# A change to a kernel

A Trainium2 kernel in Tile for eight cores. Each change is traced through the code before it is run; then its result is given, and at the end why.

## The inputs

From the reference program:

~~~python
kernel_name = 'mk_recurrent_d1_jaxref_r4_9e49bf'
~~~

The reference program's inputs, by name, type and shape, before any split over the cores:

~~~text
L0_attn_hidden_states: bfloat16 [4, 512, 512]
L0_attn_slope_rate: bfloat16 [16, 1, 1]
L0_attn_w_qkv: bfloat16 [6144, 512]
L0_attn_w_gate: bfloat16 [2048, 512]
L0_attn_w_out: bfloat16 [512, 2048]
L0_attn_norm_w: bfloat16 [2048]
L0_ffn_router_weight: bfloat16 [64, 512]
L0_ffn_router_bias: bfloat16 [64]
L0_ffn_expert_bias: bfloat16 [64, 512]
~~~

## The kernel

This version passes the check below.

~~~python
import concourse.bass as bass
import concourse.tile as tile
from concourse import mybir
from concourse.libnrt import (
    PhysicalAddress,
    get_dma_mask_from_physical,
    logical_to_physical_core_id,
)
from concourse.masks import make_identity
BF = mybir.dt.bfloat16
F32 = mybir.dt.float32
ACT = mybir.ActivationFunctionType
ALU = mybir.AluOpType
AX = mybir.AxisListType
POOL = mybir.EngineType.Pool
NH = 8
NT = 4
LN_EPS = 1e-5
RMS_EPS = 1e-6
def input_shard_spec():
    return {
        "L0_attn_hidden_states": (("core_a", "core_b"), None, None),
        "L0_attn_slope_rate": ("hbm", None, None),
        "L0_attn_w_qkv": ("hbm", None),
        "L0_attn_w_gate": ("hbm", None),
                "L0_attn_norm_w": ("hbm",),
            }
def _target(arm, rank):
    lg = arm.logical
    phys = logical_to_physical_core_id(
        lg - lg % 8 + rank, arm.node_id_4, trn_type="TRN2"
    )
    pa = PhysicalAddress.from_phys(phys)
    return pa, get_dma_mask_from_physical(arm.pa.phys, phys)
def kernel(tc, ins, outs):
    nc = tc.nc
    x = ins["L0_attn_hidden_states"]
    slope = ins["L0_attn_slope_rate"]
    wqkv = ins["L0_attn_w_qkv"]
    wgate = ins["L0_attn_w_gate"]
    wout = ins["L0_attn_w_out"]
    normw = ins["L0_attn_norm_w"]
    rw = ins["L0_ffn_router_weight"]
    rb = ins["L0_ffn_router_bias"]
    eb = ins["L0_ffn_expert_bias"]
    out = outs[0]
    with (
        tc.sbuf_pool(name="const", bufs=1) as cp,
        tc.sbuf_pool(name="work", bufs=2) as wp,
        tc.psum_pool(name="ps", bufs=1) as pp,
        tc.manual_schedule(),
    ):
        _body(tc, cp, wp, pp, x, slope, wqkv, wgate, wout, normw, rw, rb, eb, out)
def _body(tc, cp, wp, pp, x, slope, wqkv, wgate, wout, normw, rw, rb, eb, out):
    nc = tc.nc
    xt = cp.tile([128, NT, 512], BF, name="xt")
    slf = cp.tile([128, 8], F32, name="slf")
    nc.gpsimd.dma_start(
        out=slf[:], in_=slope.rearrange("h a b -> (a b) h").to_broadcast([128, 8])
    )
    for t in range(NT):
        eng = (nc.sync, nc.scalar)[t % 2]
        eng.dma_start(out=xt[:, t, :], in_=x[0, t * 128 : (t + 1) * 128, :])
    wq = cp.tile([128, NH, 4, 384], BF, name="wq")
    wg = cp.tile([128, 4, 1024], BF, name="wg")
    wo = cp.tile([128, 2 * NH, 512], BF, name="wo")
    rwt = cp.tile([128, 4, 64], BF, name="rwt")
    rwl = cp.tile([96, 512], BF, name="rwl")
    rbt = cp.tile([128, 64], BF, name="rbt")
    ebt = cp.tile([128, 512], BF, name="ebt")
    def load_head(h):
        nc.sync.dma_start(
            out=wq[:, h, :, :], in_=wqkv[h * 384 : (h + 1) * 384, :], transpose=True
        )
    def load_g(a, b):
        nc.sync.dma_start(
            out=wg[:, :, a * 128 : b * 128],
            in_=wgate[a * 128 : b * 128, :],
            transpose=True,
        )
    for h in range(2):
        nc.sync.dma_start(
            out=wq[:, h, :, 256:384],
            in_=wqkv[h * 384 + 256 : h * 384 + 384, :],
            transpose=True,
        )
    def load_qk(h):
        nc.sync.dma_start(
            out=wq[:, h, :, 0:256],
            in_=wqkv[h * 384 : h * 384 + 256, :],
            transpose=True,
        )
    load_qk(0)
    load_g(0, 2)
    load_qk(1)
    load_head(2)
    load_g(2, 4)
    load_head(3)
    load_head(4)
    wo_src = []
    def load_wo(a):
        if a == 0:
            hb = nc.sync.partition_id() & 1
            wo_src.append(nc.sync.snap(hb * 1024))
            wo_src.append(nc.sync.snap(1024 - hb * 1024))
        nc.sync.dma_start(
            out=wo[:, a * 8 : a * 8 + 8, :],
            in_=wout[:, bass.ds(wo_src[a], 1024)],
            transpose=True,
        )
    def load_after(h):
        if h == 1:
            load_g(4, 8)
            load_head(5)
        if h == 2:
            load_head(6)
            load_head(7)
        if h in (3, 4):
            load_wo(h - 3)
    warm = cp.tile([128, 512], BF, name="warm")
    nc.vector.memset(warm[:], 0.0)
    ident = cp.tile([128, 128], BF, name="ident")
    make_identity(nc, ident[:])
    ones_col = cp.tile([128, 1], BF, name="ones_col")
    nc.vector.memset(ones_col[:], 1.0)
    wb = cp.tile([128, 2, 64], BF, name="wb")
    mhalf = cp.tile([128, 4], F32, name="mhalf")
    nc.vector.memset(mhalf[:], -0.5)
    dist = cp.tile([128, 256], F32, name="dist")
    nc.gpsimd.iota(
        dist[:, 0:128],
        pattern=[[-1, 128]],
        base=0,
        channel_multiplier=1,
        allow_small_or_imprecise_dtypes=True,
    )
    nc.gpsimd.iota(
        dist[:, 128:256],
        pattern=[[-1, 128]],
        base=-1,
        channel_multiplier=0,
        allow_small_or_imprecise_dtypes=True,
    )
    kdd = cp.tile([128, 1], F32, name="kdd")
    nc.vector.tensor_copy(kdd[:], dist[:, 127:128])
    nc.vector.tensor_scalar_min(dist[:, 0:128], dist[:, 0:128], 0.0)
    primed = cp.tile([128, 1], F32, name="primed")
    nc.scalar.activation(primed[:], mhalf[:, 0:1], ACT.Exp)
    nc.gpsimd.dma_start(out=rwl[0:64, :], in_=rw[:, :])
    nc.gpsimd.dma_start(
        out=rwl[64:72, 0:128], in_=normw.rearrange("(h e) -> h e", e=128)
    )
    ps_warm = pp.tile([128, 512], F32, name="ps_warm", tag="sc", bufs=3)
    for i in range(9):
        if i == 5:
            pid_pe = nc.tensor.snap(nc.tensor.partition_id() & 1)
            own_pe = nc.tensor.snap(pid_pe * 256)
        nc.tensor.matmul(
            ps_warm[:], lhsT=warm[:, 0:128], rhs=warm[:], start=True, stop=True
        )
    st = cp.tile([128, NT, 6], F32, name="st")
    mv = cp.tile([128, NT, 2], F32, name="mv")
    rstd = cp.tile([128, NT], F32, name="rstd")
    ve = cp.tile([128, NT], F32, name="ve")
    xn = cp.tile([128, NT, 512], BF, name="xn")
    xnt = cp.tile([128, 4, 512], BF, name="xnt")
    mk = cp.tile([128, NH, 256], BF, name="mk")
    l128 = cp.tile([128, 8], F32, name="l128")
    kdec = cp.tile([128, 8], F32, name="kdec")
    nwh = cp.tile([128, 8], F32, name="nwh")
    def stats(t):
        nc.vector.bn_stats(out=st[:, t, :], in_=xt[:, t, :])
    def aggr(t):
        nc.vector.bn_aggr(out=mv[:, t, :], in_=st[:, t, :])
    def root(t):
        if t == 1:
            nc.gpsimd.tensor_scalar(
                ve[:, 1:2], vs1[:], 1.0 / 512, LN_EPS, op0=ALU.mult, op1=ALU.add
            )
        else:
            nc.vector.tensor_scalar(
                ve[:, t : t + 1], mv[:, t, 1:2], LN_EPS, None, op0=ALU.add
            )
        nc.gpsimd.tensor_tensor(
            out=rstd[:, t : t + 1],
            in0=ve[:, t : t + 1],
            in1=mhalf[:, 0:1],
            op=ALU.pow,
        )
    nm1 = cp.tile([128, 1], F32, name="nm1")
    vs1 = cp.tile([128, 1], F32, name="vs1")
    junk = cp.tile([128, 512], BF, name="junk")
    def stats_act():
        nc.scalar.activation(
            junk[:], xt[:, 1, :], ACT.Copy, scale=-1.0 / 512, accum_out=nm1[:]
        )
        nc.scalar.activation(
            junk[:], xt[:, 1, :], ACT.Square, bias=nm1[:], accum_out=vs1[:]
        )
    def apply(t):
        nc.vector.tensor_scalar(
            xn[:, t, :],
            xt[:, t, :],
            nm1[:] if t == 1 else mv[:, t, 0:1],
            rstd[:, t : t + 1],
            op0=ALU.add if t == 1 else ALU.subtract,
            op1=ALU.mult,
        )
    def trans(t):
        ps_x = pp.tile([128, 4, 128], BF, name="ps_x", tag="proj", bufs=3)
        for k in range(4):
            nc.tensor.transpose(
                ps_x[:, k, :], xn[:, t, k * 128 : (k + 1) * 128], ident[:]
            )
        return ps_x
    def evac(t, ps_x):
        if t >= 2:
            nc.vector.tensor_copy(xnt[:, :, t * 128 : (t + 1) * 128], ps_x[:])
        else:
            nc.scalar.copy(xnt[:, :, t * 128 : (t + 1) * 128], ps_x[:])
    def mk_exp(h):
        nc.scalar.activation(
            mk[:, h, 0:256], dist[:], ACT.Exp, scale=slf[:, h : h + 1]
        )
    def mk_fix(h):
        nc.gpsimd.affine_select(
            out=mk[:, h, 0:128],
            in_=mk[:, h, 0:128],
            pattern=[[1, 128]],
            compare_op=ALU.is_ge,
            fill=0.0,
            base=0,
            channel_multiplier=-1,
        )
    vv = cp.tile([128, NT, NH, 128], BF, name="vv")
    qT = cp.tile([128, NH, 512], BF, name="qT")
    kT = cp.tile([128, NH, 512], BF, name="kT")
    gw = cp.tile([128, NH, 512], BF, name="gw")
    hT = cp.tile([128, 2, 6, 256], BF, name="hT")
    hL = cp.tile([128, 2, 2, 256], BF, name="hL")
    sq = cp.tile([128, NH, 512], BF, name="sq")
    def v_part(ps, p, u, i):
        t = 2 * u + i
        for k in range(4):
            nc.tensor.matmul(
                ps[:, i, :, :],
                lhsT=xnt[:, k, t * 128 : (t + 1) * 128],
                rhs=wq[:, 2 * p : 2 * p + 2, k, 256:384],
                start=(k == 0),
                stop=(k == 3),
            )
    def v_tile(tag="proj"):
        return pp.tile([128, 2, 2, 128], F32, name="ps_v", tag=tag, bufs=3)
    def v_head(h):
        ps = pp.tile([128, NT, 128], F32, name="ps_v", tag="proj", bufs=3)
        for t in range(NT):
            for k in range(4):
                nc.tensor.matmul(
                    ps[:, t, :],
                    lhsT=xnt[:, k, t * 128 : (t + 1) * 128],
                    rhs=wq[:, h, k, 256:384],
                    start=(k == 0),
                    stop=(k == 3),
                )
        nc.scalar.activation(vv[:, :, h, :], ps[:], ACT.Silu)
    def v_act(p, u, ps):
        nc.scalar.activation(
            vv[:, 2 * u : 2 * u + 2, 2 * p : 2 * p + 2, :], ps[:], ACT.Silu
        )
    def proj(w):
        ps = pp.tile([128, 512], F32, name="ps_p", tag="proj", bufs=3)
        for k in range(4):
            nc.tensor.matmul(
                ps[:], lhsT=w(k), rhs=xnt[:, k, :], start=(k == 0), stop=(k == 3)
            )
        return ps
    def proj_k(h):
        ps = proj(lambda k: wq[:, h, k, 128:256])
        nc.scalar.activation(kT[:, h, :], ps[:], ACT.Silu)
    def proj_q(h):
        ps = proj(lambda k: wq[:, h, k, 0:128])
        nc.scalar.activation(qT[:, h, :], ps[:], ACT.Silu)
    def qk(h):
        proj_k(h)
        proj_q(h)
    def gate_mm(h):
        ps = proj(lambda k: wg[:, k, h * 128 : (h + 1) * 128])
        tg = wp.tile([128, 512], F32, name="tg")
        nc.scalar.activation(tg[:], ps[:], ACT.Tanh, scale=0.5)
        return tg
    def gate_w(h, tg):
        nc.vector.tensor_scalar(
            gw[:, h, :], tg[:], 1.0, nwh[:, h : h + 1], op0=ALU.add, op1=ALU.mult
        )
    def gate(h):
        gate_w(h, gate_mm(h))
    stats_act()
    mk_exp(0)
    stats(0)
    aggr(0)
    root(0)
    root(1)
    stats(2)
    xs = [None] * NT
    apply(0)
    xs[0] = trans(0)
    evac(0, xs[0])
    mk_exp(1)
    aggr(2)
    root(2)
    stats(3)
    aggr(3)
    root(3)
    ps_r = pp.tile([128, 4, 72], BF, name="ps_r", tag="misc", bufs=2)
    for k in range(4):
        n = 72 if k == 0 else 64
        nc.tensor.transpose(
            ps_r[:, k, 0:n],
            rwl[0:n, k * 128 : (k + 1) * 128],
            ident[0:n, 0:n],
        )
    v0 = v_tile("sc")
    v_part(v0, 0, 0, 0)
    for t in (1, 2, 3):
        apply(t)
        xs[t] = trans(t)
        if t == 1:
            evac(1, xs[1])
    evac(2, xs[2])
    evac(3, xs[3])
    v_part(v0, 0, 0, 1)
    v1 = v_tile("sc")
    v_part(v1, 0, 1, 0)
    v_part(v1, 0, 1, 1)
    nc.scalar.activation(l128[:], slf[:], ACT.Exp, scale=-128.0)
    nc.scalar.activation(kdec[:], slf[:], ACT.Exp, scale=kdd[:])
    mk_exp(2)
    nc.vector.tensor_copy(rwt[:], ps_r[:, :, 0:64])
    nc.vector.tensor_scalar(nwh[:], ps_r[:, 0, 64:72], 0.5, None, op0=ALU.mult)
    pid_v = nc.vector.snap(nc.vector.partition_id() & 1)
    own_v = nc.vector.snap(pid_v * 2)
    for h in range(3, NH):
        mk_exp(h)
    nc.gpsimd.dma_start(
        out=rbt[:], in_=rb.rearrange("(a e) -> a e", a=1).to_broadcast([128, 64])
    )
    for h in range(NH):
        mk_fix(h)
    for t in range(2):
        nc.gpsimd.dma_start(out=ebt[t * 64 : t * 64 + 64, :], in_=eb[:, :])
    qk(0)
    ps_l = pp.tile([128, 2, 64], F32, name="ps_l", tag="misc", bufs=2)
    for t in range(2):
        for k in range(4):
            nc.tensor.matmul(
                ps_l[:, t, :],
                lhsT=xnt[:, k, bass.ds(own_pe + t * 128, 128)],
                rhs=rwt[:, k, :],
                start=(k == 0),
                stop=(k == 3),
            )
    mx = cp.tile([128, 2], F32, name="mx")
    lg = cp.tile([128, 2, 64], F32, name="lg")
    for t in range(2):
        nc.vector.tensor_add(lg[:, t, :], ps_l[:, t, :], rbt[:])
    nc.vector.reduce_max(mx[:], lg[:], axis=AX.X)
    nc.vector.tensor_scalar(mx[:], mx[:], -0.5, None, op0=ALU.mult)
    th = cp.tile([128, 2, 64], F32, name="th")
    den = cp.tile([128, 2, 64], F32, name="den")
    ex = cp.tile([128, 2, 64], F32, name="ex")
    se = cp.tile([128, 2], F32, name="se")
    rs = cp.tile([128, 2], F32, name="rs")
    sw = cp.tile([128, 2], F32, name="sw")
    m8 = cp.tile([128, 2, 8], F32, name="m8")
    rest = cp.tile([128, 2, 64], F32, name="rest")
    wbt = cp.tile([128, 128], BF, name="wbt")
    gg = cp.tile([128, 2, 512], BF, name="gg")
    def router_tanh():
        for t in range(2):
            nc.scalar.activation(
                th[:, t, :],
                lg[:, t, :],
                ACT.Tanh,
                bias=mx[:, t : t + 1],
                scale=0.5,
            )
        nc.gpsimd.tensor_scalar(
            den[:], th[:], -1.0, 1.0, op0=ALU.mult, op1=ALU.add
        )
        nc.gpsimd.tensor_scalar(th[:], th[:], 1.0, None, op0=ALU.add)
    def router_exp():
        nc.vector.reciprocal(den[:], den[:])
    def router_sum():
        nc.vector.tensor_mul(ex[:], th[:], den[:])
        nc.vector.reduce_sum(se[:], ex[:], axis=AX.X)
    def router_topk():
        for t in range(2):
            nc.vector.max(out=m8[:, t, :], in_=ex[:, t, :])
            nc.vector.match_replace(
                out=rest[:, t, :],
                in_to_replace=m8[:, t, :],
                in_values=ex[:, t, :],
                imm_value=0.0,
            )
    def router_weights():
        nc.vector.reciprocal(rs[:], se[:])
        nc.vector.reduce_sum(sw[:], m8[:], axis=AX.X)
        nc.vector.tensor_mul(sw[:], sw[:], rs[:])
        nc.vector.tensor_sub(rest[:], ex[:], rest[:])
        for t in range(2):
            nc.vector.tensor_scalar(
                wb[:, t, :], rest[:, t, :], rs[:, t : t + 1], None, op0=ALU.mult
            )
    def router_tr():
        ps_w = pp.tile([128, 128], BF, name="ps_w", tag="misc", bufs=2)
        nc.tensor.transpose(ps_w[:], wb[:].rearrange("p a e -> p (a e)"), ident[:])
        nc.vector.tensor_copy(wbt[:], ps_w[:])
    def router_mm():
        ps_f = [
            pp.tile([128, 512], F32, name="ps_f", tag="misc", bufs=2) for _ in range(2)
        ]
        for t in range(2):
            nc.tensor.matmul(
                ps_f[t][:],
                lhsT=wbt[t * 64 : t * 64 + 64, :],
                rhs=ebt[t * 64 : t * 64 + 64, :],
                start=True,
                stop=True,
            )
        return ps_f
    def router_out(t, ps_f):
        fp = wp.tile([128, 512], F32, name="fp")
        nc.vector.scalar_tensor_tensor(
            fp[:],
            xn[:, bass.ds(own_v + t, 1), :].rearrange("p a f -> p (a f)"),
            sw[:, t : t + 1],
            ps_f[t][:],
            op0=ALU.mult,
            op1=ALU.add,
        )
        return fp
    def router_silu(t, fp):
        nc.scalar.activation(gg[:, t, :], fp[:], ACT.Silu)
    def ktr(h):
        ps = pp.tile([128, 3, 128], BF, name="ps_k", tag="sc", bufs=3)
        for j in range(3):
            nc.tensor.transpose(
                ps[:, j, :], kT[:, h, j * 128 : (j + 1) * 128], ident[:]
            )
        kd = wp.tile([128, 3, 128], BF, name="kd")
        nc.scalar.activation(kd[:], ps[:], ACT.Copy, scale=kdec[:, h : h + 1])
        return kd
    def ktd(h):
        kr = wp.tile([128, 3, 128], BF, name="kr")
        nc.sync.dma_start(out=kr[:], in_=kT[:, h, 0:384], transpose=True)
        load_after(h)
        return kr
    def kd_scale(h, kr):
        kd = wp.tile([128, 3, 128], BF, name="kds")
        nc.vector.tensor_scalar(kd[:], kr[:], kdec[:, h : h + 1], None, op0=ALU.mult)
        return kd
    def scores(h):
        qd = wp.tile([128, 3, 128], BF, name="qd")
        nc.vector.tensor_tensor(
            out=qd[:],
            in0=qT[:, h, 128:512].rearrange("p (a f) -> p a f", a=3),
            in1=mk[:, h : h + 1, 128:256].to_broadcast([128, 3, 128]),
            op=ALU.mult,
        )
        ps = pp.tile([128, 4, 128], F32, name="ps_a", tag="sc", bufs=3)
        for j in range(4):
            nc.tensor.matmul(
                ps[:, j, :],
                lhsT=kT[:, h, j * 128 : (j + 1) * 128],
                rhs=qT[:, h, j * 128 : (j + 1) * 128],
                start=True,
                stop=True,
            )
        pt = wp.tile([128, 4, 128], BF, name="pt")
        nc.vector.tensor_tensor(
            out=pt[:],
            in0=ps[:],
            in1=mk[:, h : h + 1, 0:128].to_broadcast([128, 4, 128]),
            op=ALU.mult,
        )
        return pt, qd
    def states(h, kd):
        ps = pp.tile([128, 3, 128], F32, name="ps_kv", tag="sc", bufs=3)
        for j in range(3):
            nc.tensor.matmul(
                ps[:, j, :], lhsT=kd[:, j, :], rhs=vv[:, j, h, :], start=True, stop=True
            )
        kv = wp.tile([128, 3, 128], BF, name="kv")
        nc.vector.tensor_copy(kv[:, 0, :], ps[:, 0, :])
        for j in (1, 2):
            nc.vector.scalar_tensor_tensor(
                kv[:, j, :],
                kv[:, j - 1, :],
                l128[:, h : h + 1],
                ps[:, j, :],
                op0=ALU.mult,
                op1=ALU.add,
            )
        return kv
    def mix(dst, h, blocks):
        pt, qd = pts[h]
        for j in blocks:
            nc.tensor.matmul(
                dst(j),
                lhsT=vv[:, j, h, :],
                rhs=pt[:, j, :],
                start=(j == blocks[0]),
                stop=(j == 0),
                skip_group_check=True,
            )
        for j in blocks:
            if j > 0:
                nc.tensor.matmul(
                    dst(j),
                    lhsT=kvs[h][:, j - 1, :],
                    rhs=qd[:, j - 1, :],
                    start=False,
                    stop=True,
                    skip_group_check=True,
                )
    def av_mm(h):
        ps = pp.tile([128, 512], F32, name="ps_o", tag="proj", bufs=3)
        mix(lambda j: ps[:, j * 128 : (j + 1) * 128], h, range(4))
        return ps
    def gated(h, ps):
        nc.vector.tensor_tensor(
            out=hT[:, :, h, :],
            in0=ps[:].rearrange("p (a f) -> p a f", a=2),
            in1=gw[:, h, :].rearrange("p (a f) -> p a f", a=2),
            op=ALU.mult,
        )
    def squared(h, ps):
        nc.scalar.activation(sq[:, h, :], ps[:], ACT.Square)
    def av(h):
        ps = av_mm(h)
        gated(h, ps)
        squared(h, ps)
    sqa = cp.tile([128, 512], F32, name="sqa")
    sqb = cp.tile([128, 512], BF, name="sqb")
    def add_sq(h):
        nc.gpsimd.tensor_tensor(
            out=sqb[:] if h == 6 else sqa[:],
            in0=sq[:, 0, :] if h == 1 else sqa[:],
            in1=sq[:, h, :],
            op=ALU.add,
        )
    def sums(ps_ss, src, first):
        for t in range(NT):
            nc.tensor.matmul(
                ps_ss[:, t : t + 1],
                lhsT=src[:, t * 128 : (t + 1) * 128],
                rhs=ones_col[:],
                start=(first and t == 0),
                stop=not first,
                skip_group_check=True,
            )
    hx = cp.tile([128, NH, 256], BF, name="hx")
    ssr = cp.tile([128, NT], F32, name="ssr")
    ssb = cp.tile([128, NT], F32, name="ssb")
    PIECES = (
        (0, 0, 256),
        (0, 256, 512),
        (1, 0, 128),
        (1, 128, 256),
        (1, 256, 384),
        (1, 384, 512),
    )
    STORES = ((0, 0, 256), (0, 256, 512), (1, 0, 256), (1, 256, 512))
    stores = [cp.tile([128, 8, 256], BF, name=f"gath{i}") for i in range(4)]
    gath = stores[:2] + [
        s_[:, :, a * 128 : a * 128 + 128] for s_ in stores[2:] for a in range(2)
    ]
    is0 = nc.sync.partition_id() == 0
    RG = [list(range(8))]
    pts = {}
    kvs = {}
    fps = {}
    krs = {}
    kds = {}
    for h in range(6):
        if h > 0:
            proj_k(h)
            krs[h] = ktd(h)
            kvs[h - 1] = states(h - 1, kds[h - 1])
            proj_q(h)
            av(h - 1)
        if h == 0:
            v_act(0, 0, v0)
            v_act(0, 1, v1)
        if h == 5:
            router_tr()
        tg = gate_mm(h)
        if h == 0:
            kds[0] = ktr(0)
        pts[h] = scores(h)
        gate_w(h, tg)
        if h > 0:
            kds[h] = kd_scale(h, krs[h])
        if h > 0:
            (None, router_exp, router_sum, router_topk, router_weights, list)[h]()
        if h == 0:
            router_tanh()
        if h == 5:
            ps_f = router_mm()
            fps[0] = router_out(0, ps_f)
        if h > 0:
            v_head(h + 1)
        if h > 1:
            add_sq(h - 1)
    proj_k(6)
    kvs[5] = states(5, kds[5])
    proj_q(6)
    kd = ktr(6)
    av(5)
    probe = cp.tile([1, 8], BF, name="probe")
    nc.gpsimd.tensor_copy(probe[:], hT[0:1, 0, 5, 0:8])
    with tc.collective(
        replica_groups=RG,
        shared_outs=[hx[:], ssr[:]] + [g_[:] for g_ in stores],
        sems=9,
    ) as cc:
        def send(*parts):
            for arm in tc.SwitchCoreId([POOL], n=256):
                rank = arm.logical % 8
                pa, mask = _target(arm, rank ^ 1)
                for dst, src, sem in parts:
                    cc.remote_dma(
                        dst,
                        src(rank),
                        remote_sem=cc.sems[sem],
                        pid=pa.pnc,
                        routing_id=pa.rid,
                        dma_engine_mask=mask,
                    )
        def heads(lo, hi, sem):
            if lo >= 6:
                src = lambda rank: hL[:, 1 - rank % 2, lo - 6 : hi - 6, :]
                return hx[:, lo:hi, :], src, sem
            return hx[:, lo:hi, :], lambda rank: hT[:, 1 - rank % 2, lo:hi, :], sem
        def send_heads(lo, hi, sem):
            send(heads(lo, hi, sem))
        ys = {}
        def oproj(i, heads, src, first=False, last=False):
            t, f0, f1 = PIECES[i]
            ps = ys[i][:, 0 : f1 - f0]
            for n, h in enumerate(heads):
                if src == "own":
                    g_, hh = (hT, h) if h < 6 else (hL, h - 6)
                    lhsT = g_[
                        :, bass.ds(pid_pe, 1), hh, t * 128 : (t + 1) * 128
                    ].rearrange("p a f -> p (a f)")
                    w = wo[:, h, f0:f1]
                else:
                    lhsT = hx[:, h, t * 128 : (t + 1) * 128]
                    w = wo[:, 8 + h, f0:f1]
                nc.tensor.matmul(
                    ps,
                    lhsT=lhsT,
                    rhs=w,
                    start=(first and n == 0),
                    stop=(last and n == len(heads) - 1),
                    skip_group_check=True,
                )
        send(heads(0, 2, 0), heads(2, 4, 0), heads(4, 6, 0))
        tg = gate_mm(7)
        router_silu(0, fps[0])
        fps[1] = router_out(1, ps_f)
        pts[6] = scores(6)
        add_sq(5)
        v_head(7)
        router_silu(1, fps[1])
        kvs[6] = states(6, kd)
        gate_w(7, tg)
        qk(7)
        kd = ktr(7)
        ys[0] = pp.tile([128, 512], F32, name="ps_y0", tag="sc", bufs=3)
        o6 = av_mm(6)
        squared(6, o6)
        o6n = cp.tile([128, 512], F32, name="o6n")
        nc.scalar.activation(o6n[:], o6[:], ACT.Copy, scale=nwh[:, 6:7])
        add_sq(6)
        cc.wait_inc(cc.sems[0], 48, acquire=[hx[:, 0:6, :]])
        oproj(0, range(2), "prt", first=True)
        pts[7] = scores(7)
        kvs[7] = states(7, kd)
        tg6 = gate_mm(6)
        oproj(0, range(2, 6), "prt")
        nc.vector.scalar_tensor_tensor(
            hL[:, :, 0, :],
            tg6[:].rearrange("p (a f) -> p a f", a=2),
            1.0,
            o6n[:].rearrange("p (a f) -> p a f", a=2),
            op0=ALU.add,
            op1=ALU.mult,
        )
        o7 = [
            pp.tile([128, 256], F32, name="ps_o7", tag="misc", bufs=2) for _ in range(2)
        ]
        for a in range(2):
            mix(
                lambda j: o7[a][:, (j - 2 * a) * 128 : (j - 2 * a + 1) * 128],
                7,
                range(2 * a, 2 * a + 2),
            )
            nc.scalar.activation(
                sq[:, 7, a * 256 : a * 256 + 256], o7[a][:], ACT.Square
            )
        for a in range(2):
            nc.vector.tensor_tensor(
                out=hL[:, a, 1, :],
                in0=o7[a][:],
                in1=gw[:, 7, a * 256 : a * 256 + 256],
                op=ALU.mult,
            )
        oproj(0, range(4), "own")
        ps_ss = pp.tile([128, 8], F32, name="ps_ss", tag="sc", bufs=3)
        sums(ps_ss, sqb, True)
        sums(ps_ss, sq[:, 7, :], False)
        nc.vector.tensor_scalar(
            ssb[:],
            ps_ss[:, 0:NT],
            1.0 / 2048,
            0.5 * RMS_EPS,
            op0=ALU.mult,
            op1=ALU.add,
        )
        send((ssr[:], lambda rank: ssb[:], 2), heads(6, 8, 1))
        ys[1] = pp.tile([128, 512], F32, name="ps_y1", tag="sc", bufs=3)
        oproj(0, (4, 5), "own")
        oproj(1, range(6), "prt", first=True)
        oproj(0, (6, 7), "own")
        oproj(1, range(2), "own")
        cc.wait_inc(cc.sems[1], 16, acquire=[hx[:, 6:8, :]])
        cc.wait_inc(cc.sems[2], 16, acquire=[ssr[:]])
        tot = cp.tile([128, 2], F32, name="tot")
        rr = [cp.tile([128, 1], F32, name=f"rr{t}") for t in range(2)]
        own2 = bass.ds(own_v, 2)
        nc.vector.tensor_add(tot[:], ssb[:, own2], ssr[:, own2])
        for t in range(2):
            nc.gpsimd.tensor_tensor(
                out=rr[t][:],
                in0=tot[:, t : t + 1],
                in1=mhalf[:, 0:1],
                op=ALU.pow,
            )
        oproj(0, (6, 7), "prt", last=True)
        oproj(1, range(2, 8), "own")
        oproj(1, (6, 7), "prt", last=True)
        for i in range(2, 6):
            ys[i] = pp.tile(
                [128, 512],
                F32,
                name=f"ps_y{i}",
                tag="proj" if i < 5 else "misc",
                bufs=3 if i < 5 else 2,
            )
        for i in range(2, 6):
            oproj(i, range(8), "own", first=True)
            oproj(i, range(8), "prt", last=True)
        for i, (t, f0, f1) in enumerate(PIECES):
            t1 = wp.tile([128, f1 - f0], BF, name=f"t1{f1 - f0}")
            nc.vector.scalar_tensor_tensor(
                t1[:],
                ys[i][:, 0 : f1 - f0],
                rr[t][:],
                gg[:, t, f0:f1],
                op0=ALU.mult,
                op1=ALU.mult,
            )
            nc.vector.tensor_tensor(
                out=gath[i][:, 0, :],
                in0=t1[:],
                in1=xt[:, bass.ds(own_v + t, 1), f0:f1].rearrange("p a f -> p (a f)"),
                op=ALU.add,
            )
        for arm in tc.SwitchCoreId([POOL], n=256):
            rank = arm.logical % 8
            pa, mask = _target(arm, 0)
            for i in range(len(PIECES)):
                if rank == 0:
                    cc.wait_inc(cc.sems[3 + i], 80, acquire=[gath[i][:, 1:8, :]])
                else:
                    cc.remote_dma(
                        gath[i][:, rank, :],
                        gath[i][:, 0, :],
                        remote_sem=cc.sems[3 + i],
                        pid=pa.pnc,
                        routing_id=pa.rid,
                        dma_engine_mask=mask,
                    )
        ov = out.rearrange("b (h t p) f -> t p (b h) f", h=2, t=2)
        for i, (t, f0, f1) in enumerate(STORES):
            nc.sync.dma_start(out=ov[t, :, :, f0:f1], in_=stores[i][:], cond=is0)
~~~

## The check

Each version is built for the chip and then run in the instruction-level simulator with its race detector on. The run must end, and the outputs must be finite and agree with the reference within bounds. A version can fail by a data race, a semaphore race, a deadlock, NaN or inf, wrong values, a read of memory that it has not written, or a refusal by the build. The simulator fills memory that was never written with NaN and refuses most reads of bytes that still belong to an earlier tile. Tile gives a tile its slot at its first write; tiles of one tag take their slots in the order in which the code first writes them, while other ready work may be reordered; a deadlock over slots is found when the kernel is built. The race detector takes semaphore waits and drains, with what follows from them, as order. Queue order serves between TensorE's matmuls and transposes, except in the row-tile case below; on another engine it does not order a compute instruction's write after an earlier compute instruction's read, whatever the distance. It also counts as data races, when nothing orders them, two engines on one PSUM bank and 32-partition quadrant, reads included; two matmuls from different row tiles of one tiling mode into one bank and quadrant; and two Pool instructions in which different Q7 cores both read or both write the same 16 partitions, the cores being counted from each operand's start partition. A wait on an engine's compute instruction covers its earlier compute instructions. Most reads of SBUF or PSUM bytes last written under another tensor's name are refused, padding included.

## Change 1, to the kernel above

~~~diff
--- before.py
+++ after.py
@@ -126,6 +126,8 @@
     wb = cp.tile([128, 2, 64], BF, name="wb")
     mhalf = cp.tile([128, 4], F32, name="mhalf")
     nc.vector.memset(mhalf[:], -0.5)
+    epst = cp.tile([128, 1], F32, name="epst")
+    nc.vector.memset(epst[:], LN_EPS)
     dist = cp.tile([128, 256], F32, name="dist")
     nc.gpsimd.iota(
         dist[:, 0:128],
@@ -145,7 +147,7 @@
     nc.vector.tensor_copy(kdd[:], dist[:, 127:128])
     nc.vector.tensor_scalar_min(dist[:, 0:128], dist[:, 0:128], 0.0)
     primed = cp.tile([128, 1], F32, name="primed")
-    nc.scalar.activation(primed[:], mhalf[:, 0:1], ACT.Exp)
+    nc.scalar.activation(primed[:], epst[:], ACT.Ln)
     nc.gpsimd.dma_start(out=rwl[0:64, :], in_=rw[:, :])
     nc.gpsimd.dma_start(
         out=rwl[64:72, 0:128], in_=normw.rearrange("(h e) -> h e", e=128)
@@ -172,21 +174,21 @@
         nc.vector.bn_stats(out=st[:, t, :], in_=xt[:, t, :])
     def aggr(t):
         nc.vector.bn_aggr(out=mv[:, t, :], in_=st[:, t, :])
-    def root(t):
-        if t == 1:
-            nc.gpsimd.tensor_scalar(
-                ve[:, 1:2], vs1[:], 1.0 / 512, LN_EPS, op0=ALU.mult, op1=ALU.add
-            )
-        else:
-            nc.vector.tensor_scalar(
-                ve[:, t : t + 1], mv[:, t, 1:2], LN_EPS, None, op0=ALU.add
-            )
+    def root_pool(t):
+        nc.vector.tensor_scalar(
+            ve[:, t : t + 1], mv[:, t, 1:2], LN_EPS, None, op0=ALU.add
+        )
         nc.gpsimd.tensor_tensor(
             out=rstd[:, t : t + 1],
             in0=ve[:, t : t + 1],
             in1=mhalf[:, 0:1],
             op=ALU.pow,
         )
+    def root_act(lo, hi, var, scale):
+        nc.scalar.activation(
+            ve[:, lo:hi], var, ACT.Ln, bias=epst[:], scale=scale
+        )
+        nc.scalar.activation(rstd[:, lo:hi], ve[:, lo:hi], ACT.Exp, scale=-0.5)
     nm1 = cp.tile([128, 1], F32, name="nm1")
     vs1 = cp.tile([128, 1], F32, name="vs1")
     junk = cp.tile([128, 512], BF, name="junk")
@@ -214,19 +216,23 @@
             )
         return ps_x
     def evac(t, ps_x):
-        if t >= 2:
+        if t % 2:
             nc.vector.tensor_copy(xnt[:, :, t * 128 : (t + 1) * 128], ps_x[:])
         else:
             nc.scalar.copy(xnt[:, :, t * 128 : (t + 1) * 128], ps_x[:])
-    def mk_exp(h):
-        nc.scalar.activation(
-            mk[:, h, 0:256], dist[:], ACT.Exp, scale=slf[:, h : h + 1]
-        )
-    def mk_fix(h):
+    dsl = cp.tile([128, NH, 256], F32, name="dsl")
+    def mk_scale(lo, hi):
+        for h in range(lo, hi):
+            nc.gpsimd.tensor_scalar(
+                dsl[:, h, :], dist[:], slf[:, h : h + 1], None, op0=ALU.mult
+            )
+    def mk_exp(lo, hi):
+        nc.scalar.activation(mk[:, lo:hi, :], dsl[:, lo:hi, :], ACT.Exp)
+    def mk_fix(lo, hi):
         nc.gpsimd.affine_select(
-            out=mk[:, h, 0:128],
-            in_=mk[:, h, 0:128],
-            pattern=[[1, 128]],
+            out=mk[:, lo:hi, 0:128],
+            in_=mk[:, lo:hi, 0:128],
+            pattern=[[0, hi - lo], [1, 128]],
             compare_op=ALU.is_ge,
             fill=0.0,
             base=0,
@@ -295,22 +301,16 @@
     def gate(h):
         gate_w(h, gate_mm(h))
     stats_act()
-    mk_exp(0)
     stats(0)
     aggr(0)
-    root(0)
-    root(1)
+    root_pool(0)
+    mk_scale(0, 4)
+    root_act(1, 2, vs1[:], 1.0 / 512)
     stats(2)
-    xs = [None] * NT
-    apply(0)
-    xs[0] = trans(0)
-    evac(0, xs[0])
-    mk_exp(1)
+    stats(3)
     aggr(2)
-    root(2)
-    stats(3)
     aggr(3)
-    root(3)
+    root_act(2, 4, mv[:, 2:4, 1:2].rearrange("p a b -> p (a b)"), 1.0)
     ps_r = pp.tile([128, 4, 72], BF, name="ps_r", tag="misc", bufs=2)
     for k in range(4):
         n = 72 if k == 0 else 64
@@ -319,33 +319,36 @@
             rwl[0:n, k * 128 : (k + 1) * 128],
             ident[0:n, 0:n],
         )
+    xs = []
+    for t in range(NT):
+        apply(t)
+        xs.append(trans(t))
+        if t == 0:
+            evac(0, xs[0])
+        if t == 2:
+            evac(2, xs[2])
+    evac(1, xs[1])
+    evac(3, xs[3])
     v0 = v_tile("sc")
     v_part(v0, 0, 0, 0)
-    for t in (1, 2, 3):
-        apply(t)
-        xs[t] = trans(t)
-        if t == 1:
-            evac(1, xs[1])
-    evac(2, xs[2])
-    evac(3, xs[3])
     v_part(v0, 0, 0, 1)
     v1 = v_tile("sc")
     v_part(v1, 0, 1, 0)
     v_part(v1, 0, 1, 1)
+    mk_exp(0, 4)
     nc.scalar.activation(l128[:], slf[:], ACT.Exp, scale=-128.0)
     nc.scalar.activation(kdec[:], slf[:], ACT.Exp, scale=kdd[:])
-    mk_exp(2)
     nc.vector.tensor_copy(rwt[:], ps_r[:, :, 0:64])
     nc.vector.tensor_scalar(nwh[:], ps_r[:, 0, 64:72], 0.5, None, op0=ALU.mult)
     pid_v = nc.vector.snap(nc.vector.partition_id() & 1)
     own_v = nc.vector.snap(pid_v * 2)
-    for h in range(3, NH):
-        mk_exp(h)
+    mk_scale(4, 8)
+    mk_exp(4, 8)
     nc.gpsimd.dma_start(
         out=rbt[:], in_=rb.rearrange("(a e) -> a e", a=1).to_broadcast([128, 64])
     )
-    for h in range(NH):
-        mk_fix(h)
+    mk_fix(0, 4)
+    mk_fix(4, 8)
     for t in range(2):
         nc.gpsimd.dma_start(out=ebt[t * 64 : t * 64 + 64, :], in_=eb[:, :])
     qk(0)
~~~

### Trace

1. Hunks in order.
   - Adds `epst` [128,1] F32, memset by VectorE to `LN_EPS`.
   - `primed` now comes from Ln of `epst` instead of Exp of `mhalf`.
   - `root` splits into `root_pool` (VectorE add, Pool pow) and `root_act` (ScalarE Ln into `ve`, Exp into `rstd`).
   - `evac` picks its engine by `t % 2`.
   - Adds `dsl` [128,8,256] F32. `mk_scale`, `mk_exp` and `mk_fix` take a range of heads.
   - The prologue is reordered: four `ps_x` tiles of tag "proj" (three slots), `v0` first written after them, `stats(3)` moved up.
   - Masks are made in two groups of four heads, with `mk_scale(4, 8)` in between.

2. `epst`: who writes it before the first read? `nc.vector.memset(epst[:], LN_EPS)` stands before `primed`, and Tile derives the cross-engine wait from that tile's access. The input to Ln is 1e-5, giving about -11.5, which is finite. `primed` is read nowhere. ACTIVATE takes a [128,1] pointer bias, so `bias=epst[:]` is legal.

3. Is the arithmetic of `root_act` the same root? For t=1, `vs1` holds the sum of (x - mean)^2, because `nm1` is -mean and Square has bias `nm1`. Ln(vs1/512 + 1e-5), then Exp(-0.5 · that), is (var + eps)^-0.5. That equals the removed Pool pair: `1.0 / 512, LN_EPS` followed by pow with -0.5. For t=2,3 the call passes scale 1.0 and the variance column of `mv`, so ve = ln(var + eps) and rstd = exp(-0.5·ve). `apply` reads only `rstd`, never `ve`, so the log left in `ve` harms nothing. Tile 0 keeps the pow. Table error for exp is about 165 ULP by the Trainium skill's page "ScalarE: Activation LUTs", far below bf16 rounding of `xn`. The same page puts exp and ln in one set; a switch of set would cost time only.

4. Operand `mv[:, 2:4, 1:2].rearrange("p a b -> p (a b)")`: columns at element offsets 5 and 7 of `mv`, so a has step 2 and count 2, b has step 1 and count 1. Folding a unit b into a gives step 2, count 2, which is one valid free dimension. The output `ve[:, 2:4]` is [128,2], so shapes match. A merge that demanded step_a = step_b · count_b would object (2 against 1); the code of that merge is left out, and the resulting pattern itself is legal. This stays a small doubt about the build. Both columns are written: `aggr(2)` and `aggr(3)` precede the call, and each writes mean and variance.

5. Columns of `rstd` now have writers Pool (0) and ScalarE (1, then 2:4), with VectorE as reader. Is any column read unwritten? `apply(0)` reads column 0, from `root_pool(0)`. `apply(1)` reads column 1 and `nm1`, from `root_act(1, 2, …)` and `stats_act`. `apply(2)` and `apply(3)` read columns 2 and 3. Every writer is emitted before `apply(0)`, and Tile places the waits. ScalarE's own Ln-to-Exp through `ve` is a same-engine read after write; Tile tracks that too, as it does for `nm1` into Square.

6. Slots of "proj" (3). The order of first writes is ps_x0, ps_x1, ps_x2, ps_x3, then `qk(0)`'s tile.
   - `trans(0)` takes slot 0, then `evac(0)` on ScalarE.
   - `trans(1)` takes slot 1, with no evacuation yet.
   - `trans(2)` takes slot 2, then `evac(2)` on ScalarE.
   - `trans(3)` needs a free slot; slot 0 frees once its only reader, `evac(0)`, is done.

   Can `evac(0)` be stuck behind something that waits for `trans(3)`? The ScalarE queue is stats_act, root_act(1), root_act(2,4), evac 0, evac 2. `root_act(2, 4)` waits for `aggr(3)` on VectorE, which stands before `apply(0)`. `evac(0)` then waits only for `trans(0)`. The VectorE queue is apply 0..3, evac 1, evac 3. `apply(3)` needs rstd column 3, already produced by ScalarE, not `trans(3)`, so `evac(1)` is reached. `qk(0)`'s `proj_k` and `proj_q` tiles take slots that the evacuations free, and `evac(2)` follows `evac(0)` on ScalarE. No cycle.

7. Two engines in one bank? Each `ps_x` is 4·128·2 = 1024 bytes, padded to a bank of its own. `evac(0)` reads ps_x0's bank and `evac(1)` ps_x1's while PE writes other slots. A reuse of slot 0 by ps_x3 waits for the release of ps_x0. In `xnt` the four evacuations write disjoint columns t·128.

8. Tag "sc": `ps_warm` slot 0, `v0` slot 1, `v1` slot 2, then `ktr(0)` back to slot 0. This order is unchanged. `v_part(v0, 0, 0, 0)` reads xnt columns 0:128, from `evac(0)`; the other parts read columns of evac 1, 2, 3, all emitted above. Within `v0`'s bank each group of four matmuls finishes before the next start flag, so clearing the bits disturbs no open sum. Tag "misc": ps_r, then ps_l, unchanged.

9. `mk_scale`: Pool multiplies `dist[:]` (SBUF F32) by `slf[:, h : h + 1]`, a [128,1] scalar, with no PSUM operand. `dist` comes from the two iotas and VectorE's min on 0:128; `slf` from the first DMA. Both are written before the call. Heads 0..3 then 4..7 fill all of `dsl`: h=0 covers columns 0:256 of row 0, h=7 the last. All Pool operands start at partition 0 and span 128, so core k keeps its own 16 partitions, and no two cores touch the same ones.

10. `mk_exp(0, 4)` reads dsl[:,0:4,:] after `mk_scale(0, 4)`; `mk_exp(4, 8)` reads the rest after `mk_scale(4, 8)`. exp(dist·slope) equals the old exp(scale·dist). A free size of 1024 is small. `mk_fix(0, 4)` has pattern [[0,4],[1,128]], base 0, multiplier -1: the value is f - p for every head, the same causal test as before, over a [128,4,128] view. Pool's write of `mk` follows ScalarE's, and `scores` reads after. On Pool, `mk_scale(4, 8)` precedes `mk_fix(0, 4)`, while `mk_exp(4, 8)` waits for the former only, so no ring forms.

11. Space: `dsl` adds 8·256·4 = 8192 bytes. Large tiles: wq 24576, wo 16384, stores 16384, wg 8192, vv/qT/kT/gw/sq 40960, hT+hL 8192, xt/xn/xnt/mk/hx 20480. With the small tiles and about 19 KiB of work, the whole is near 175 KiB, clear of the roughly 208 KiB usable by the Trainium skill's page "SBUF — State Buffer".

12. Removed names: `root`, single-argument `mk_exp` and single-argument `mk_fix` have no remaining callers in the printed code. No collective semaphore or wait count is touched.

13. Weighing: no race, slot cycle or unwritten read was found. The riskiest access is ps_x3 in a reused slot, closed by `if t == 0: evac(0, xs[0])` ahead of `trans(3)`. The remaining doubt is the merge of `mv[:, 2:4, 1:2]` at build. The forecast is that the version passes.

Verdict before the run: it passes the check (chance of passing: 86 in 100).

### Result

The version passed the check.

## Why change 1 passed

A near version read memory that it had not written, or went out of bounds:

~~~text
concourse.bass_interp.WorkerFailure: Worker process crashed during simulation: 1 (exit code 1), 2 (exit code 1), 3 (exit code 1), 4 (exit code 1), 5 (exit code 1), 6 (exit code 1), 7 (exit code 1), 8 (exit code 1)
Worker 1 raised RuntimeError: Attempt to read data for sbuf tensor dsl_177 (id: 37) accessed memory that's uninitialized
(The other workers' errors are in this exception's `raised`, and on stderr.)
~~~

From that version to this one:

~~~diff
--- before.py
+++ after.py
@@ -343,9 +343,9 @@
     pid_v = nc.vector.snap(nc.vector.partition_id() & 1)
     own_v = nc.vector.snap(pid_v * 2)
+    mk_scale(4, 8)
     mk_exp(4, 8)
     nc.gpsimd.dma_start(
         out=rbt[:], in_=rb.rearrange("(a e) -> a e", a=1).to_broadcast([128, 64])
     )
-    mk_scale(4, 8)
     mk_fix(0, 4)
     mk_fix(4, 8)
~~~

The easiest place to break was the second half of `dsl`. The old `mk_exp` read `dist[:]` directly with a per-head scale; the new one reads `dsl[:, lo:hi, :]`, whose only writer is the Pool multiply in `mk_scale`. Heads 4 to 7 therefore need `mk_scale(4, 8)` in the code before `mk_exp(4, 8)`, and this version prints those two lines in that order. `mk_scale(0, 4)` likewise stands well ahead of `mk_exp(0, 4)`.

The near version differs only in that `mk_scale(4, 8)` comes after `mk_exp(4, 8)`. Its message names the tensor: a read of `dsl_177` "accessed memory that's uninitialized". The message does not name the reader, but `mk_exp` alone reads `dsl` and `mk_scale(0, 4)` precedes `mk_exp(0, 4)`, so it is the activation over `dsl[:, 4:8, :]`. The deciding rule is that dependencies follow the order in which the code touches a tile: a read traced before its write has no write to wait for, and the later write becomes one that follows the read. The message shows the outcome.

The reordered transposes hold as well. The fourth `ps_x` reuses a "proj" slot once `evac(0, xs[0])` has read it, and that call stands before `trans(3)`. A run on a chip: not run.

The trace in hindsight. The forecast was right. Step 10 decided it: it pairs `mk_exp(0, 4)` with `mk_scale(0, 4)` and `mk_exp(4, 8)` with `mk_scale(4, 8)`, which is the order the near version breaks. Step 13 ranked the slot of the fourth `ps_x` as the riskiest access instead; that is sound as a check, but the near run fails on `dsl`. Recounted: offsets 5 and 7 in `mv`, 1024 bytes per `ps_x`, 8192 bytes for `dsl`, about 175 KiB in all. The result settles step 4's open doubt, which rested on a left-out merge: the build accepted `mv[:, 2:4, 1:2].rearrange("p a b -> p (a b)")`.

To carry over. When a change puts a new staging tile between a producer and a reader and fills it in parts, check for each part that the writing call stands before the reading call in the code, since a reader placed first has no write to wait for.
